# A change to a kernel

A Trainium2 kernel in Tile. Each change is traced through the code before it is run; then its result is given, and at the end why.

## The inputs

From the reference program:

~~~python
kernel_name = 'mk_flamingo_gated_d4_seqx_r8_5b54b5'
~~~

The reference program's inputs, by name, type and shape:

~~~text
x: float32 [32, 128, 128]
ctx_2048: float32 [32, 128, 256]
itok_Bx1_68_817: int32 [32, 1]
mask_BxS2_ik0: int32 [32, 128]
mask_BxS2_if0: int32 [32, 128]
g_xattn: float32 [4]
g_ffn: float32 [4]
L0_xattn_b: float32 [128]
L0_ffn_w1_w: float32 [512, 128]
L0_ffn_w1_s: float32 [512]
L0_ffn_w2_w: float32 [512, 128]
L0_ffn_w2_s: float32 [512]
L0_ffn_h1_w: float32 [512, 512]
L0_ffn_h1_s: float32 [512]
L0_ffn_h2_w: float32 [512, 512]
L0_ffn_h2_s: float32 [512]
L0_ffn_w3_w: float32 [128, 512]
L0_ffn_w3_s: float32 [128]
L1_xattn_w_qkv: float32 [384, 128]
L1_xattn_w_proj: float32 [128, 128]
L1_xattn_b_proj: float32 [128]
L1_ffn_g1: float32 [128]
L1_ffn_g2: float32 [128]
L1_ffn_w_down: float32 [128, 64]
L1_ffn_wq: float32 [64, 64]
L1_ffn_wk: float32 [64, 64]
L1_ffn_wv: float32 [64, 64]
L1_ffn_w_up: float32 [64, 128]
L1_ffn_router_w: float32 [128, 8]
L1_ffn_w1: float32 [8, 128, 256]
L1_ffn_w2: float32 [8, 256, 128]
L1_ffn_w3: float32 [8, 128, 256]
L2_xattn_b: float32 [1]
L2_ffn_gamma: float32 [128]
L2_ffn_beta: float32 [128]
L2_ffn_Wg: float32 [8, 128]
L2_ffn_bg: float32 [8]
L2_ffn_W1: float32 [8, 512, 128]
L2_ffn_b1: float32 [8, 512]
L2_ffn_W2: float32 [8, 128, 512]
L2_ffn_b2: float32 [8, 128]
L3_xattn_W_in: float32 [128, 128]
L3_xattn_b_in: float32 [128]
L3_xattn_g_res: float32 [128]
L3_xattn_g_init: float32 [256]
L3_ffn_w_gate: float32 [512, 128]
L3_ffn_w_up: float32 [512, 128]
L3_ffn_w_down: float32 [128, 512]
~~~

## The kernel

This version passes the check below. Parts that the changes do not touch are left out, as marked.

~~~python
import math
from contextlib import ExitStack
from itertools import chain
import ml_dtypes
import numpy as np
import concourse.bass as bass
import concourse.tile as tile
from concourse import mybir
from concourse._compat import with_exitstack
F32 = mybir.dt.float32
F32R = mybir.dt.float32r
BF = mybir.dt.bfloat16
# ... lines 13 to 18 left out
P = 128
NB = 4
E = 8
SLOTS = 512
CAP = 4096
D = 128
EPS = 1e-5
MORE = (2 * CAP - E) // SLOTS
BLOCKS = E * CAP // SLOTS + MORE + 1
MAGIC = 12582912.0
class _Cols:
    def __init__(self, **widths):
        self.at, self.n = {}, 0
        for name, w in widths.items():
            self.at[name] = (self.n, w)
            self.n += w
    def __call__(self, t, name, parts=slice(None)):
        a, w = self.at[name]
        return t[parts, a : a + w]
CST = _Cols(
# ... lines 39 to 42 left out
COL = _Cols(
    s1=4, s2=4, h1s=4, h2s=4, w3s=1, g1=1, g2=1, gamma=1, beta=1, g_res=1, b=1,
)
ROW = _Cols(g_init=128, b_proj=128, b_in=128, bg=8, gates=8, b=1)
W0 = _Cols(w1=512, w2=512, h1=2048, h2=2048, w3=512)
WA = _Cols(qkv=384, proj=128, down=64, q=64, qs=64, k=64, ks=64, v=64, up=128, router=8)
# ... lines 49 to 72 left out
):
    nc = tc.nc
    B = x.shape[0]
    NG = B // NB
    cp = ctx.enter_context(tc.tile_pool(name="const", bufs=1))
    row = cp.tile([P, ROW.n], F32, name="row")
# ... lines 79 to 83 left out
    col = cp.tile([P, COL.n], F32, name="col")
# ... lines 85 to 87 left out
    dram = ctx.enter_context(tc.tile_pool(name="stacks", bufs=1, space=DRAM))
    xs = []
# ... lines 90 to 100 left out
    wa = cp.tile([P, WA.n], F32, name="wa")
# ... lines 102 to 109 left out
    ones = CST(cst, "ones")
# ... lines 111 to 113 left out
    ones_row = ones[0:1, :]
# ... lines 115 to 119 left out
    n_units_seen, n_avs = [0], [0]
    bias0 = cp.tile([P, B], F32, name="bias0")
# ... lines 122 to 124 left out
    bias2 = cp.tile([P, B], F32, name="bias2")
# ... lines 126 to 134 left out
    with tc.tile_pool(name="prep", bufs=1) as pp, tc.tile_pool(name="prep_ps", bufs=2, space=PSUM) as ppp:
        for name, bias in (("bias0", bias0), ("bias2", bias2)):
# ... lines 137 to 139 left out
            tp = ppp.tile([3 * B, P], BF, tag="tp", name=f"tp_{name}")
# ... lines 141 to 154 left out
        sq = pool.tile([P, NB, D], F32, tag="scr", name="sq")
# ... lines 156 to 159 left out
    def layernorm(pool, a, tag="y", bufs=None, halves=False):
        s = pool.tile([P, NB], F32, tag="st", name="s")
        nc.vector.tensor_reduce(s, a, AX.X, ALU.add)
        nc.vector.tensor_scalar(s, s, -1.0 / D, None, ALU.mult)
        xc = pool.tile([P, NB, D], F32, tag="scr", name="xc")
        nc.vector.tensor_tensor(xc, a, bc(s), ALU.add)
        r = rms_scale(pool, xc)
        y = pool.tile([P, NB, D], F32, tag=tag, name="y", bufs=bufs)
        if halves:
            for e in range(2):
                nc.vector.tensor_tensor(
                    y[:, :, 64 * e : 64 * (e + 1)].rearrange("p b (h d) -> p b h d", d=8),
                    xc.rearrange("p b (h e d) -> p e b h d", e=2, d=8)[:, e],
                    r[:, :, None, None].to_broadcast([P, NB, 8, 8]), ALU.mult,
                )
        else:
            nc.vector.tensor_tensor(y, xc, bc(r), ALU.mult)
        return y
    def transposed(psum, a, n=D, bufs=None):
        tp = psum.tile([P, NB, P], F32, tag="tp", name="tp", bufs=bufs)
        for b in range(NB):
            nc.tensor.transpose(tp[:n, b, :], a[:, b, :], ident)
        return tp[:n]
    def flat(a):
        return a.rearrange("p b s -> p (b s)")
    def add_gated(xg, i, res):
        nc.vector.scalar_tensor_tensor(flat(xg), flat(res), gates[:, i : i + 1], flat(xg), ALU.mult, ALU.add)
    def augmented(pool, src, H, dv, tag, engine):
        va = pool.tile([P, NB, H, dv + 1], F32, tag=tag, name=tag, bufs=3)
        engine(va[:, :, :, 0:dv], src.rearrange("p b (h d) -> p b h d", h=H))
        nc.gpsimd.memset(va[:, :, :, dv : dv + 1], 1.0)
        return va
    def parts_of(pool, src, H, name, query, scale=None):
        n = src.shape[0]
        d = n // H
        hml = pool.tile([P, 3, NB * P], BF, tag="hml", name="hml")[:n]
        whole = pool.tile([P, NB * P], F32, tag="whole", name="whole", bufs=1)[:n]
        rest = pool.tile([P, NB * P], F32, tag="rest", name="rest", bufs=1)[:n]
        if scale is None:
            nc.scalar.copy(whole, src)
        else:
            nc.scalar.mul(whole, src, scale)
        nc.gpsimd.tensor_copy(hml[:, 0], whole)
        nc.vector.tensor_tensor(rest, whole, hml[:, 0], ALU.subtract)
        nc.gpsimd.tensor_copy(hml[:, 1], rest)
        nc.vector.tensor_tensor(hml[:, 2], rest, hml[:, 1], ALU.subtract)
        if query:
            t = dram.tile([d, 3, H, NB * P], BF, name=name)
            for c in range(3):
                nc.sync.dma_start(out=t[:, c].rearrange("d h n -> h d n"), in_=hml[:, c])
        else:
            t = dram.tile([H, d, 3, 3 * NB * P], BF, name=name)
            nc.sync.dma_start(
                out=t.rearrange("h d a n -> (h d) a n"),
# ... lines 214 to 248 stand in the diff
                        out=dst.rearrange("p m b k -> p (m b k)"),
                        in_=src[:, None, :].to_broadcast([3 * self.d, 3, 4 * NB * P]),
                    )
                else:
                    src = parts.rearrange("(h e) d a (c n) -> e (d a c) h n", e=self.halves, n=NB * P)[e]
# ... lines 254 to 260 stand in the diff
                    in_=rows[:, None, :].to_broadcast([3, 4, NB * P]),
# ... lines 262 to 273 stand in the diff
                self.turn(self.AHEAD)
                next(before, None)
# ... lines 276 to 281 stand in the diff
            place = self.place.pop(0)
            ready = bool(self.afters)
            for do in to_finish + place:
                do()
            to_finish.clear()
            if len(self.todo) > ahead:
                self.todo[0][0]()
            if self.last:
                _, products, after = self.last
                products()
                if after:
# ... lines 293 to 316 stand in the diff
            if n_keys == 1:
                return [[(2 * bp, 0), (2 * bp + 1, 0)]]
            return [[(2 * bp + i, 0), (2 * bp + i, 1)] for i in range(2)]
        def product(dst, stat, mov, b, start, whole):
            n = r.halves
            for h in range(4):
                for e in range(n):
                    rows = slice(0, P if whole and e == n - 1 else 96)
# ... lines 325 to 328 left out
        def unit(u):
            state = {}
            def maxima(bp):
                if bp == 0:
                    if u not in loaded:
                        loaded[u] = r.loads(g, q, keys, u)
                    if u + 1 < n_units:
# ... lines 336 to 342 stand in the diff
                    sc = psum.tile([P, 2, 512], F32, tag="sc", name="sc", bufs=2)
                    for i, (b, c) in enumerate(halves):
                        if causal:
                            nc.tensor.matmul(
                                sc[:, i].rearrange("p (h k) -> p h k", h=4), lhsT=ident_b,
                                rhs=CBF(cbf, "causal")[:, None, :].to_broadcast([P, 4, P]),
                                start=True, stop=False, skip_group_check=True,
                            )
                        product(sc[:, i], dq, ks[c], b, not causal, False)
# ... lines 352 to 368 left out
            def placed(negp, dq):
                tp = psum.tile([48, P], BF, tag="tp", name="tpn")
                nc.tensor.transpose(tp, negp.rearrange("p c x -> p (c x)"), ident_b)
                rows = pool.tile([48, P], BF, tag="mrows", name="mrows")
                nc.vector.tensor_copy(rows, tp)
                first = 4 * (r.halves - 1)
                nc.sync.dma_start(
                    out=dq[96:99, first : first + 4].rearrange("p h b q -> p (h b) q"), in_=rows
                )
            def weights(bp):
                dq, ks = loaded[u]
                state[bp] = []
                for halves in tiles_of(bp):
# ... lines 382 to 388 stand in the diff
                        nc.gpsimd.affine_select(
                            out=heads, in_=heads, pattern=[[0, 8], [1, P]], compare_op=ALU.is_ge, fill=0.0,
                            base=0, channel_multiplier=-1,
                        )
                    state[bp].append((halves, w))
# ... lines 394 to 400 stand in the diff
                        for h in range(4):
                            nc.tensor.matmul(
                                av[32 * h : 32 * h + dv + 1, b * P : (b + 1) * P],
                                lhsT=values[c][:, b, 4 * u + h, :], rhs=w[:, i, h, :],
                                start=c == 0, stop=c == n_keys - 1,
                            )
                ot = pool.tile([P, NB, P], F32, tag="ot", name="ot", bufs=1)
                nc.scalar.copy(flat(ot), av)
                to_finish.append(lambda: normalized(ot))
            def normalized(ot):
                tp = psum.tile([P, NB, 4, 32], F32, tag="tp", name="tpo")
# ... lines 412 to 425 left out
    class Routes:
        def __init__(self, keep, name):
            self.name = name
            self.slot = keep.tile([P, NG, 2, NB], I32, name=f"slot_{name}")
            self.weight = keep.tile([P, NG, 2, NB], F32, name=f"weight_{name}")
            self.total = keep.tile([P, E], BF, name=f"total_{name}")
            nc.vector.memset(self.total, 0.0)
            self.room = by_expert.pop()
        def rows(self):
# ... lines 435 to 439 left out
        def take(self, pool, psum, g, logits, rows, gate, eps):
# ... lines 441 to 473 left out
            pos = psum.tile([P, NB, E], F32, tag="tp", name="pos")
# ... lines 475 to 500 left out
            cnt = psum.tile([E, 1], F32, tag="tp", name="cnt")
# ... lines 502 to 507 left out
            pe = psum.tile([1, 2, E], F32, tag="tp", name="pe")
# ... lines 509 to 516 left out
            row = pool.tile([1, 3, n], F32, tag="row", name="row", bufs=1)
# ... lines 518 to 527 left out
        def run(self, pool, psum, weights, cols, turned, hidden, n_f, finish):
# ... lines 529 to 539 left out
            def load(i):
                block, e = static(i) if i < E else dynamic(i - E)
                w = pool.tile([P, cols.n], F32, tag="w", name="w", bufs=3)
                nc.sync.dma_start(out=w, in_=weights[e].rearrange("o p n -> (o p) n"))
                xt = pool.tile([P, SLOTS // P, D], F32, tag="xt", name="xt", bufs=3)
                ins = nc.sync.dma_start(
                    out=xt.rearrange("p c d -> p (c d)"), in_=self.room[block].rearrange("o p n -> (o p) n")
                )
                self.apart(ins, "tiles", "no two tiles share a block")
                return block, w, xt
            def first(i):
                block, w, xt = loaded.pop(i)
                xT = pool.tile([P, SLOTS], F32, tag="xT", name="xT")
                turned(xT, flat(transposed(psum, xt)))
                return block, w, hidden(w, xT)
            def second(block, w, hid):
                y = psum.tile([P, SLOTS], F32, tag="y", name="ye", bufs=1)
                w2 = cols(w, "w2").rearrange("p (f d) -> p f d", d=D)
# ... lines 558 to 566 left out
                self.apart(ins, "tiles", "no two tiles share a block")
# ... lines 568 to 570 left out
            hid, done = first(0), None
            for i in range(n):
                if i + 2 < n:
                    loaded[i + 2] = load(i + 2)
                after = first(i + 1) if i + 1 < n else None
                if done:
                    third(*done)
                done = second(*hid)
                hid = after
            third(*done)
        def fetch(self, pool, g):
            got = pool.tile([P, 2, NB, D], F32, tag="got", name="got")
            for b in range(NB):
                for k in range(2):
                    nc.gpsimd.indirect_dma_start(
                        out=got[:, k, b, :], out_offset=None, in_=self.rows(),
                        in_offset=bass.IndirectOffsetOnAxis(ap=self.slot[:, g, k, b : b + 1], axis=0),
                    )
            return got
        def add(self, g, got):
            for b in range(NB):
                for k in range(2):
                    nc.vector.scalar_tensor_tensor(
# ... lines 594 to 609 stand in the diff
        avs = []
        for i in range(bufs):
# ... lines 612 to 754 stand in the diff
                nc.vector.tensor_tensor(h, y, bc(rms_scale(pool, y)), ALU.mult)
# ... lines 756 to 762 stand in the diff
                yield
                rot = {}
# ... lines 765 to 775 stand in the diff
                        ts.append(t)
                    r = flat(ts[0])
# ... lines 778 to 799 stand in the diff
                    )
                x1 = pool.tile([P, NB, D], F32, tag="x1", name="x1", bufs=1)
                nc.vector.tensor_tensor(x1, po, y, ALU.add)
                add_gated(xs[g], 5, x1)
                yield
# ... lines 805 to 818 stand in the diff
                nc.scalar.mul(xT, tp, COL(col, "g2"))
            def swiglu(w, xT):
                hid = pool.tile([P, 2, SLOTS], F32, tag="hid", name="hid", bufs=3)
                for f in range(2):
                    fs = slice(f * P, (f + 1) * P)
                    p1 = psum.tile([P, SLOTS], F32, tag="h", name="p1", bufs=4)
                    nc.tensor.matmul(p1, lhsT=E1(w, "w1")[:, fs], rhs=xT, start=True, stop=True)
                    p3 = psum.tile([P, SLOTS], F32, tag="h", name="p3", bufs=4)
                    nc.tensor.matmul(p3, lhsT=E1(w, "w3")[:, fs], rhs=xT, start=True, stop=True)
                    sil = pool.tile([P, SLOTS], F32, tag="sil", name="sil", bufs=3)
                    nc.scalar.activation(sil, p1, AF.Silu)
                    nc.vector.tensor_tensor(hid[:, f, :], p3, sil, ALU.mult)
                return hid
            def finish(yT, w, y):
                nc.scalar.copy(yT, y)
            routes1.run(pool, psum, e1_d, E1, turned, swiglu, 2, finish)
# ... lines 835 to 842 stand in the diff
                    gots[0] = routes1.fetch(pool, 0)
                if g + 1 < NG:
                    gots[g + 1] = routes1.fetch(pool, g + 1)
                routes1.add(g, gots.pop(g))
                y = layernorm(pool, xs[g], halves=True)
                yield
# ... lines 849 to 858 stand in the diff
                yield
                yn = layernorm(pool, y, tag="yn", bufs=2)
                add_gated(xs[g], 6, y)
                yield
                fT = pool.tile([P, NB, P], F32, tag="fT", name="fT", bufs=1)
                nc.vector.tensor_scalar(
                    flat(fT), flat(transposed(psum, yn)), COL(col, "gamma"), COL(col, "beta"), ALU.mult, ALU.add
                )
                pl = psum.tile([P, NB, 8], F32, tag="tp", name="pl")
                for b in range(NB):
                    nc.tensor.matmul(pl[:, b, :], lhsT=fT[:, b, :], rhs=wg, start=True, stop=False)
                    nc.tensor.matmul(
                        pl[:, b, :], lhsT=ones_row, rhs=ROW(row, "bg", slice(0, 1)), start=False, stop=True
# ... lines 872 to 878 stand in the diff
                nc.vector.tensor_scalar(xT, tp, COL(col, "gamma"), COL(col, "beta"), ALU.mult, ALU.add)
            def gelu(w, xT):
                hid = pool.tile([P, 4, SLOTS], F32, tag="hid", name="hid", bufs=3)
                for f in range(4):
                    ph = psum.tile([P, SLOTS], F32, tag="h", name="ph", bufs=4)
                    nc.tensor.matmul(
                        ph, lhsT=E2(w, "w1")[:, f * P : (f + 1) * P], rhs=xT, start=True, stop=True
                    )
                    nc.scalar.activation(hid[:, f, :], ph, AF.Gelu, bias=E2(w, "b1")[:, f : f + 1])
# ... lines 888 to 891 left out
    w3 = load_weights(ctx, W3, w3_d, W3.at, "w3")
    with ExitStack() as stack:
        pool = stack.enter_context(tc.tile_pool(name="x3", bufs=2))
        psum = stack.enter_context(tc.tile_pool(name="x3_ps", bufs=2, space=PSUM))
# ... lines 896 to 905 left out
        for g in range(NG):
# ... lines 907 to 913 left out
            for b in range(NB):
                at = g * NB + b
# ... lines 916 to 918 left out
        after = routes2.fetch(pool, 0)
        for g in range(NG):
            bs = slice(g * NB, (g + 1) * NB)
            got = after
            after = routes2.fetch(pool, g + 1) if g + 1 < NG else None
# ... lines 924 to 966 left out
        stack.enter_context(nc.allow_low_precision(reason="small integers, exact in bfloat16"))
        pool, psum = mlp_pools(stack, "f3")
# ... lines 969 to 983 left out
            t = pool.tile([P, 512], F32, tag="wt", name="wt")
# ... lines 985 to 1007 left out
            tp = psum.tile([P, NB, P], BF, tag="tp", name="tpq")
# ... lines 1009 to 1021 left out
                sil = pool.tile([P, 512], F32, tag="sil", name="sil")
# ... lines 1023 to 1034 left out
                tp = psum.tile([P, 4, P], BF, tag="tp", name="tph")
# ... lines 1036 to 1045 left out
            t = pool.tile([P, NB, D], F32, tag="scr", name="t")
# ... lines 1047 to 1063 left out
    parts = dict(
        ident=np.eye(P), cosq=0.5 * cos, sinq=0.5 * sin, cosk=cos, sink=sin,
        iota_s=np.tile(p, (P, 1)), decay=decay, tri=tri, ones=np.ones((P, P)), iota_p=p[:, None],
        rev=np.tile(8 - np.arange(8), (P, 1)), room=np.tile(CAP * np.arange(E) - 1, (P, 1)),
    )
    cst = np.concatenate([np.asarray(parts[n], np.float32) for n in CST.at], axis=1)
    later = np.where(p[None, :] > p[:, None], -1e30, 0.0)
    parts = dict(
        ident=np.eye(P), ones=np.ones((P, P)),
        causal=later, tri=tri,
    )
# ... lines 1075 to 1088 left out
    row = np.concatenate([
        i["L3_xattn_g_init"][:D], i["L1_xattn_b_proj"], i["L3_xattn_b_in"], i["L2_ffn_bg"],
        i["g_xattn"], i["g_ffn"], i["L2_xattn_b"],
    ])
# ... lines 1093 to 1096 left out
        ctx_kT=ctx[:, :, :D].transpose(2, 0, 1),
# ... lines 1098 to 1103 left out
        col=pack(
            COL, s1=column(i["L0_ffn_w1_s"]), s2=column(i["L0_ffn_w2_s"]), h1s=column(i["L0_ffn_h1_s"]),
            h2s=column(i["L0_ffn_h2_s"]), w3s=column(i["L0_ffn_w3_s"]),
             g1=column(i["L1_ffn_g1"]), g2=column(i["L1_ffn_g2"]),
            gamma=column(i["L2_ffn_gamma"]), beta=column(i["L2_ffn_beta"]), g_res=column(i["L3_xattn_g_res"]),
            b=column(i["L0_xattn_b"]),
        ),
        row=row,
        w0=pack(
            W0, w1=i["L0_ffn_w1_w"].T, w2=i["L0_ffn_w2_w"].T, h1=by_chunk(i["L0_ffn_h1_w"].T),
            h2=by_chunk(i["L0_ffn_h2_w"].T), w3=by_chunk(i["L0_ffn_w3_w"].T),
        ),
        wa=pack(
            WA, qkv=i["L1_xattn_w_qkv"].T, proj=i["L1_xattn_w_proj"].T, down=i["L1_ffn_w_down"],
            q=i["L1_ffn_wq"], qs=swapped(i["L1_ffn_wq"]), k=i["L1_ffn_wk"],
            ks=swapped(i["L1_ffn_wk"]), v=i["L1_ffn_wv"], up=i["L1_ffn_w_up"], router=i["L1_ffn_router_w"],
        ),
# ... lines 1121 to 1132 left out
        w3=pack(
            W3, w_in=i["L3_xattn_W_in"].T, gate=i["L3_ffn_w_gate"].T, up=i["L3_ffn_w_up"].T,
            down=by_chunk(i["L3_ffn_w_down"].T),
        ),
        wg=i["L2_ffn_Wg"].T,
    )
def kernel(**inputs):
# ... lines 1140 to 1143 left out
    for name, a in _layout({k: np.asarray(v) for k, v in inputs.items()}).items():
        a = np.ascontiguousarray(a)
        arrays[f"in_{name}_dram"] = a
        args.append(nc.dram_tensor(f"in_{name}_dram", a.shape, mybir.dt.from_np(a.dtype), kind="ExternalInput").ap())
    args.append(nc.dram_tensor("out_0_dram", inputs["x"].shape, F32, kind="ExternalOutput").ap())
# ... lines 1149 to 1152 left out
~~~

## The check

Each version is built for the chip and then run in the instruction-level simulator with its race detector on. The run must end, and the outputs must be finite and agree with the reference within bounds. A version can fail by a data race, a semaphore race, a deadlock, NaN or inf, wrong values, a read of memory that it has not written, or a refusal by the build. The simulator fills memory that was never written with NaN and refuses most reads of bytes that still belong to an earlier tile. Tile gives a tile its slot at its first write; tiles of one tag take their slots in the order in which the code first writes them, while other ready work may be reordered; a deadlock over slots is found when the kernel is built. The race detector takes semaphore waits and drains, with what follows from them, as order. Queue order serves between TensorE's matmuls and transposes, except in the row-tile case below; on another engine it does not order a compute instruction's write after an earlier compute instruction's read, whatever the distance. It also counts as data races, when nothing orders them, two engines on one PSUM bank and 32-partition quadrant, reads included; two matmuls from different row tiles of one tiling mode into one bank and quadrant; and two Pool instructions in which different Q7 cores both read or both write the same 16 partitions, the cores being counted from each operand's start partition. A wait on an engine's compute instruction covers its earlier compute instructions. Most reads of SBUF or PSUM bytes last written under another tensor's name are refused, padding included.

## Change 1, to the kernel above

~~~diff
--- before.py
+++ after.py
@@ -214,35 +214,38 @@
                 in_=hml.rearrange("p c n -> p (c n)")[:, None, :].to_broadcast([n, 3, 3 * NB * P]),
             )
         return t
+    class Slots:
+        def __init__(self, pool, name, n, blocks=4, ones=(96, 99)):
+            self.at, self.tiles, self.readied = 0, [], {}
+            for i in range(n):
+                t = pool.tile([P, blocks, NB, P], BF, name=f"stack_{name}{i}", bufs=1)
+                eng = nc.vector if i % 2 == 0 else nc.gpsimd
+                rows = t.rearrange("p m b k -> p (m b k)")
+                eng.memset(rows, 0.0)
+                if ones:
+                    eng.memset(rows[ones[0] : ones[1]], 1.0)
+                self.tiles.append(t)
+        def ready(self, rows, value):
+            for i in range(len(self.tiles)):
+                self.readied.setdefault(i, []).append((rows, value))
+        def take(self):
+            i = self.at % len(self.tiles)
+            self.at += 1
+            for rows, value in self.readied.pop(i, []):
+                nc.gpsimd.memset(self.tiles[i].rearrange("p m b k -> p (m b k)")[rows], value)
+            return self.tiles[i]
     class Stacks:
-        N = 5
-        def __init__(self, pool, psum, avs, H, d, n_keys, bias=None):
-            self.pool, self.psum, self.avs, self.bias = pool, psum, avs, bias
+        def __init__(self, H, d, queries, keys, bias=None, readied=()):
+            self.bias, self.slots, self.readied = bias, [queries] + keys, readied
             self.H, self.halves = H, max(1, d // 8)
             self.d = d // self.halves
-            self.blocks = 4 * self.halves
-            self.slots, self.ahead = {}, {}
-            for n in ["q"] + [f"k{i}" for i in range(n_keys)]:
-                tiles = []
-                for i in range(self.N):
-                    t = pool.tile([P, self.blocks, NB, P], BF, name=f"stack_{n}{i}", bufs=1)
-                    eng = nc.vector if i % 2 == 0 else nc.gpsimd
-                    rows = t.rearrange("p m b k -> p (m b k)")
-                    eng.memset(rows, 0.0)
-                    if n == "q" and bias:
-                        eng.memset(rows[64:96], 1.0)
-                    if n != "q":
-                        eng.memset(rows[96:99], 1.0)
-                    tiles.append(t)
-                self.slots[n] = [0, tiles]
+            self.ahead = {}
         def load(self, n, parts, at, group):
-            slot = self.slots[n]
-            t = slot[1][slot[0] % self.N]
-            slot[0] += 1
+            t = self.slots[n].take()
             heads = slice(0, 9 * self.d)
             for e in range(self.halves):
                 dst = t[heads, 4 * e : 4 * (e + 1)]
-                if n == "q":
+                if n == 0:
                     first = (self.H * e + 4 * at) * NB * P
                     src = parts.rearrange("d c h n -> (d c) (h n)")[:, first : first + 4 * NB * P]
                     nc.sync.dma_start(
@@ -254,7 +257,7 @@
                     nc.sync.dma_start(
                         out=dst.rearrange("p m b k -> p m (b k)"), in_=src[:, 4 * at : 4 * (at + 1)]
                     )
-            if n != "q" and self.bias:
+            if n and self.bias:
                 rows = bias_rows[self.bias][:, group * NB * P : (group + 1) * NB * P]
                 nc.sync.dma_start(
                     out=t[72:75, 0:4].rearrange("p m b k -> p m (b k)"),
@@ -262,12 +265,15 @@
                 )
             return t
         def loads(self, group, q, keys, at):
-            return self.load("q", q, at, group), [self.load(f"k{i}", k, at, group) for i, k in enumerate(keys)]
+            for slots, rows, value in self.readied:
+                slots.ready(rows, value)
+            self.readied = ()
+            return self.load(0, q, at, group), [self.load(i + 1, k, at, group) for i, k in enumerate(keys)]
     to_place, to_finish = [], []
     class Pipe:
-        AHEAD = 5
+        AHEAD = 4
         def __init__(self):
-            self.todo, self.last, self.afters, self.place = [], None, [], [[], []]
+            self.todo, self.last, self.afters, self.place, self.fill = [], None, [], [[]], []
         def run(self, parts, before, after):
             for weights, products in parts:
                 self.todo.append([weights, products, None])
@@ -276,6 +282,13 @@
             self.todo[-1][2] = after
             for _ in before:
                 pass
+        @staticmethod
+        def advance(queue):
+            if queue:
+                try:
+                    next(queue[0])
+                except StopIteration:
+                    queue.pop(0)
         def turn(self, ahead):
             self.place.append(to_place[:])
             to_place.clear()
@@ -293,24 +306,23 @@
                     self.afters.append(after())
             self.last = self.todo.pop(0) if len(self.todo) > ahead else None
             if ready:
-                try:
-                    next(self.afters[0])
-                except StopIteration:
-                    self.afters.pop(0)
+                self.advance(self.afters)
+            self.advance(self.fill)
         def drain(self):
             while self.todo or self.last:
                 self.turn(0)
             for do in to_finish:
                 do()
             to_finish.clear()
-            for after in self.afters:
-                for _ in after:
-                    pass
-    def attention(r, g, q, keys, values, o, following=None, causal=False):
-        pool, psum = r.pool, r.psum
-        dv = values[0].shape[-1] - 1
+            while self.afters:
+                self.advance(self.afters)
+            while self.fill:
+                self.advance(self.fill)
+    def attention(banks, r, g, q, keys, values, o, following=None, causal=False):
+        pool, psum, avs, n_weights = banks
         n_keys = len(keys)
         n_units = r.H // 4
+        dv = values[0].shape[-1] - 1
         loaded = r.ahead
         r.ahead = {}
         def tiles_of(bp):
@@ -336,7 +348,7 @@
                         loaded[u + 1] = r.loads(g, q, keys, u + 1)
                     state["mx"] = pool.tile([P, 4, NB], F32, tag="mx", name="mx")
                 elif u == n_units - 1 and following is not None:
-                    r.ahead[0] = r.loads(g + 1, *following(), 0)
+                    following()
                 dq, ks = loaded[u]
                 mx = state["mx"]
                 for halves in tiles_of(bp):
@@ -382,7 +394,7 @@
                     sc = psum.tile([P, 2, 512], F32, tag="sc", name="sct", bufs=2)
                     for i, (b, c) in enumerate(halves):
                         product(sc[:, i], ks[c], dq, b, True, True)
-                    w = pool.tile([P, 2, 4, P], F32, tag="w", name="w", bufs=4 * n_keys)
+                    w = pool.tile([P, 2, 4, P], F32, tag="w", name="w", bufs=n_weights)
                     nc.scalar.activation(w.rearrange("p i h k -> p i (h k)"), sc, AF.Exp)
                     if causal:
                         heads = w.rearrange("p i h q -> p (i h) q")
@@ -394,7 +406,7 @@
             def products(bp):
                 if bp == 0:
                     return
-                av = r.avs[n_avs[0] % len(r.avs)]
+                av = avs[n_avs[0] % len(avs)]
                 n_avs[0] += 1
                 for halves, w in state[0] + state[1]:
                     for i, (b, c) in enumerate(halves):
@@ -594,16 +606,24 @@
                         xs[g][:, b, :], got[:, k, b, :], self.weight[:, g, k, b : b + 1], xs[g][:, b, :],
                         ALU.mult, ALU.add,
                     )
-    def attention_layer(before, attend, after):
-        for _ in before(0):
+    class Layer:
+        def __init__(self, stacks, before, given, after, causal=False):
+            self.stacks, self.before, self.given, self.after, self.causal = stacks, before, given, after, causal
+        def begin(self, g):
+            q, keys, _, _ = self.given(g)
+            self.stacks.ahead[0] = self.stacks.loads(g, q, keys, 0)
+    def attend(pipe, banks, jobs):
+        layer, g = jobs[0]
+        for _ in layer.before(g):
             pass
-        pipe = Pipe()
-        for g in range(NG):
-            pipe.run(attend(g), before(g + 1) if g + 1 < NG else iter(()), lambda g=g: after(g))
+        for i, (layer, g) in enumerate(jobs):
+            then, n = jobs[i + 1] if i + 1 < len(jobs) else (None, None)
+            parts = attention(
+                banks, layer.stacks, g, *layer.given(g), (lambda: then.begin(n)) if then else None, layer.causal
+            )
+            pipe.run(parts, then.before(n) if then else iter(()), lambda layer=layer, g=g: layer.after(g))
         pipe.drain()
-    def following(at, g, keys):
-        return (lambda: (at[g + 1][0], keys(g + 1))) if g + 1 < NG else None
-    def attention_pools(stack, name, bufs=2):
+    def attention_pools(stack, name, bufs, n_weights):
         pool = stack.enter_context(tc.tile_pool(name=name, bufs=2))
         stack.enter_context(nc.allow_low_precision(reason="exact parts"))
         psum = stack.enter_context(tc.tile_pool(name=f"{name}_ps", bufs=bufs, space=PSUM))
@@ -612,143 +632,152 @@
             av = psum.tile([P, 512], F32, name=f"av{i}", bufs=1)
             nc.vector.memset(av, 0.0)
             avs.append(av)
-        return pool, psum, avs
+        return pool, psum, avs, n_weights
     def mlp_pools(stack, name):
         pool = stack.enter_context(tc.tile_pool(name=name, bufs=2))
         psum = stack.enter_context(tc.tile_pool(name=f"{name}_ps", bufs=2, space=PSUM))
         return pool, psum
     def values_of(pool, g):
-        v = pool.tile([P, NB, D], F32, tag="v", name="v")
+        v = pool.tile([P, NB, D], F32, tag="v", name="v", bufs=1)
         nc.sync.dma_start(out=v, in_=ctx_all[g * NB : (g + 1) * NB, :, D:].rearrange("b s d -> s b d"))
         return v
     ctx_keys = []
     by_expert = [dram.tile([BLOCKS, P, SLOTS // P * D], F32, name=f"by_expert{i}") for i in range(2)]
+    clear = [(t, n) for t in by_expert[::-1] for n in range(0, BLOCKS, 4)]
+    routes1 = Routes(cp, "r1")
     with ExitStack() as stack:
         w0 = load_weights(stack, W0, w0_d, W0.at, "w0")
-        pool, psum, avs = attention_pools(stack, "a0", 1)
+        banks = attention_pools(stack, "s1", 1, 6)
+        pool = banks[0]
         mlp = stack.enter_context(tc.tile_pool(name="f0", bufs=1))
         psum_h = stack.enter_context(tc.tile_pool(name="f0_ps", bufs=2, space=PSUM))
-        stacks = Stacks(pool, psum, avs, 16, 8, 1, "bias0")
-        at0 = {}
-        h1 = W0(w0, "h1").rearrange("p (c o) -> p c o", c=4)
-        h2 = W0(w0, "h2").rearrange("p (c o) -> p c o", c=4)
-        w3 = W0(w0, "w3").rearrange("p (c o) -> p c o", c=4)
-        zeros = mlp.tile([P, SLOTS // P * D], F32, name="zeros")
-        nc.gpsimd.memset(zeros, 0.0)
-        clear = [(t, n) for t in by_expert for n in range(0, BLOCKS, 4)]
-        def before(g):
-            y = layernorm(pool, xs[g])
-            kT = pool.tile([P, NB * P], F32, tag="kT", name="kT", bufs=1)
-            nc.sync.dma_start(out=kT, in_=ctx_kT[:, g * NB : (g + 1) * NB, :])
-            yield
-            q = parts_of(pool, flat(transposed(psum, y)), 16, f"q0_{g}", True, 8 ** -0.5)
-            k = parts_of(pool, kT, 16, f"k0_{g}", False)
-            ctx_keys.append(k)
-            va = augmented(pool, values_of(pool, g), 16, 8, "va", nc.gpsimd.tensor_copy)
-            o = pool.tile([P, NB, D], F32, tag="o", name="o", bufs=3)
-            at0[g] = q, k, va, o
-        def attend(g):
-            q, k, va, o = at0[g]
-            return attention(stacks, g, q, [k], [va], o, following(at0, g, lambda n: [at0[n][1]]))
-        def cleared():
-            if clear:
-                t, n = clear.pop(0)
-                nc.sync.dma_start(
-                    out=t[n : n + 4].rearrange("n p m -> p n m"),
-                    in_=zeros[:, None, :].to_broadcast([P, 4, SLOTS // P * D]),
-                )
-        def after(g):
-            add_gated(xs[g], 0, at0.pop(g)[-1])
-            y = layernorm(pool, xs[g])
-            yield
-            xT = mlp.tile([P, NB * P], F32, tag="xT", name="xT")
-            nc.vector.tensor_copy(xT, flat(transposed(psum, y)))
-            h = mlp.tile([P, 4, 512], F32, tag="h", name="h", bufs=3)
-            for f in range(4):
-                fs = slice(f * P, (f + 1) * P)
-                p1 = psum_h.tile([P, 512], F32, tag="h", name="p1")
-                nc.tensor.matmul(p1, lhsT=W0(w0, "w1")[:, fs], rhs=xT, start=True, stop=True)
-                p2 = psum_h.tile([P, 512], F32, tag="h", name="p2")
-                nc.tensor.matmul(p2, lhsT=W0(w0, "w2")[:, fs], rhs=xT, start=True, stop=True)
-                sil = mlp.tile([P, 512], F32, tag="sil", name="sil", bufs=2)
-                nc.scalar.activation(sil, p1, AF.Silu, scale=COL(col, "s1")[:, f : f + 1])
-                nc.vector.scalar_tensor_tensor(
-                    h[:, f, :], p2, COL(col, "s2")[:, f : f + 1], sil, ALU.mult, ALU.mult
-                )
-                if f % 2:
-                    cleared()
-                    yield
-            for wt, sc in ((h1, "h1s"), (h2, "h2s")):
-                hn = mlp.tile([P, 4, 512], F32, tag="h", name="hn", bufs=3)
+        class psum:
+            @staticmethod
+            def tile(shape, dtype, tag=None, name=None, bufs=None):
+                return psum_h.tile(shape, dtype, tag="h", name=name)
+        pipe = Pipe()
+        queries = Slots(pool, "q", 4, ones=(64, 96))
+        keys0, keys1 = Slots(pool, "k", 4), Slots(pool, "l", 4)
+        def layer0():
+            stacks = Stacks(16, 8, queries, [keys0], "bias0")
+            at = {}
+            h1 = W0(w0, "h1").rearrange("p (c o) -> p c o", c=4)
+            h2 = W0(w0, "h2").rearrange("p (c o) -> p c o", c=4)
+            w3 = W0(w0, "w3").rearrange("p (c o) -> p c o", c=4)
+            zeros = mlp.tile([P, SLOTS // P * D], F32, name="zeros")
+            nc.gpsimd.memset(zeros, 0.0)
+            def cleared():
+                if clear:
+                    t, n = clear.pop(0)
+                    nc.sync.dma_start(
+                        out=t[n : n + 4].rearrange("n p m -> p n m"),
+                        in_=zeros[:, None, :].to_broadcast([P, 4, SLOTS // P * D]),
+                    )
+            def before(g):
+                y = layernorm(pool, xs[g], bufs=3)
+                kT = pool.tile([P, NB * P], F32, tag="xT", name="kT", bufs=1)
+                nc.sync.dma_start(out=kT, in_=ctx_kT[:, g * NB : (g + 1) * NB, :])
+                yield
+                q = parts_of(pool, flat(transposed(psum, y)), 16, f"q0_{g}", True, 8 ** -0.5)
+                k = parts_of(pool, kT, 16, f"k0_{g}", False)
+                ctx_keys.append(k)
+                va = augmented(pool, values_of(pool, g), 16, 8, "va", nc.gpsimd.tensor_copy)
+                o = pool.tile([P, NB, D], F32, tag="o", name="o", bufs=3)
+                at[g] = q, [k], [va], o
+            def mlp0(g):
+                y = layernorm(pool, xs[g], bufs=3)
+                yield
+                xT = mlp.tile([P, NB * P], F32, tag="xT", name="xT")
+                nc.vector.tensor_copy(xT, flat(transposed(psum, y)))
+                h = mlp.tile([P, 4, 512], F32, tag="h", name="h", bufs=2)
                 for f in range(4):
-                    ph = psum_h.tile([P, 512], F32, tag="h", name="ph")
-                    for c in range(4):
-                        nc.tensor.matmul(
-                            ph, lhsT=wt[:, c, f * P : (f + 1) * P], rhs=h[:, c, :], start=c == 0, stop=c == 3
-                        )
-                    nc.scalar.activation(hn[:, f, :], ph, AF.Gelu, scale=COL(col, sc)[:, f : f + 1])
+                    fs = slice(f * P, (f + 1) * P)
+                    p1 = psum_h.tile([P, 512], F32, tag="h", name="p1")
+                    nc.tensor.matmul(p1, lhsT=W0(w0, "w1")[:, fs], rhs=xT, start=True, stop=True)
+                    p2 = psum_h.tile([P, 512], F32, tag="h", name="p2")
+                    nc.tensor.matmul(p2, lhsT=W0(w0, "w2")[:, fs], rhs=xT, start=True, stop=True)
+                    sil = mlp.tile([P, 512], F32, tag="sil", name="sil", bufs=2)
+                    nc.scalar.activation(sil, p1, AF.Silu, scale=COL(col, "s1")[:, f : f + 1])
+                    nc.vector.scalar_tensor_tensor(
+                        h[:, f, :], p2, COL(col, "s2")[:, f : f + 1], sil, ALU.mult, ALU.mult
+                    )
                     if f % 2:
                         cleared()
                         yield
-                h = hn
-            po = psum_h.tile([P, NB * P], F32, tag="h", name="po")
-            for c in range(4):
-                nc.tensor.matmul(po, lhsT=w3[:, c, :], rhs=h[:, c, :], start=c == 0, stop=c == 3)
-            t = mlp.tile([P, NB, P], F32, tag="t", name="t")
-            nc.scalar.mul(flat(t), po, COL(col, "w3s"))
-            add_gated(xs[g], 4, transposed(psum, t))
-        attention_layer(before, attend, after)
-        while clear:
-            cleared()
-    with ExitStack() as stack:
-        pool, psum, avs = attention_pools(stack, "a1")
-        stacks = Stacks(pool, psum, avs, 16, 8, 2)
-        qkv = WA(wa, "qkv")
-        at1 = {}
-        def before(g):
-            y = layernorm(pool, xs[g], bufs=1)
-            yield
-            xT = pool.tile([P, NB, P], F32, tag="xT", name="xT", bufs=1)
-            nc.scalar.copy(xT, transposed(psum, y))
-            yield
-            pq = psum.tile([P, NB, P], F32, tag="tp", name="pq")
-            nc.tensor.matmul(flat(pq), lhsT=qkv[:, 0:128], rhs=flat(xT), start=True, stop=True)
-            q = parts_of(pool, flat(pq), 16, f"q1_{g}", True, 8 ** -0.5)
-            pk = psum.tile([P, NB, P], F32, tag="tp", name="pk")
-            nc.tensor.matmul(flat(pk), lhsT=qkv[:, 128:256], rhs=flat(xT), start=True, stop=True)
-            k = parts_of(pool, flat(pk), 16, f"k1_{g}", False)
-            yield
-            pv = psum.tile([P, NB, D], F32, tag="tp", name="pv")
-            for b in range(NB):
-                nc.tensor.matmul(pv[:, b, :], lhsT=xT[:, b, :], rhs=qkv[:, 256:384], start=True, stop=True)
-            va = augmented(pool, pv, 16, 8, "va", nc.scalar.copy)
-            vc = augmented(pool, values_of(pool, g), 16, 8, "vc", nc.gpsimd.tensor_copy)
-            o = pool.tile([P, NB, D], F32, tag="o", name="o", bufs=3)
-            at1[g] = q, k, va, vc, o
-        def attend(g):
-            q, k, va, vc, o = at1[g]
-            return attention(stacks, g, q, [ctx_keys[g], k], [vc, va], o, following(at1, g, lambda n: [ctx_keys[n], at1[n][1]]))
-        def after(g):
-            o = at1.pop(g)[-1]
-            oT = pool.tile([P, NB, P], F32, tag="oT", name="oT", bufs=1)
-            nc.scalar.copy(oT, transposed(psum, o))
-            yield
-            po = psum.tile([P, NB, D], F32, tag="tp", name="po")
-            for b in range(NB):
-                nc.tensor.matmul(po[:, b, :], lhsT=oT[:, b, :], rhs=WA(wa, "proj"), start=True, stop=False)
-                nc.tensor.matmul(
-                    po[:, b, :], lhsT=ones_row, rhs=ROW(row, "b_proj", slice(0, 1)), start=False, stop=True
-                )
-            add_gated(xs[g], 1, po)
-            yield
-        attention_layer(before, attend, after)
-    routes1 = Routes(cp, "r1")
-    with ExitStack() as outer:
-        with ExitStack() as stack:
-            pool, psum, avs = attention_pools(stack, "a1f")
-            stacks = Stacks(pool, psum, avs, 16, 4, 1)
-            at1f = {}
+                for wt, sc in ((h1, "h1s"), (h2, "h2s")):
+                    hn = mlp.tile([P, 4, 512], F32, tag="h", name="hn", bufs=2)
+                    for f in range(4):
+                        ph = psum_h.tile([P, 512], F32, tag="h", name="ph")
+                        for c in range(4):
+                            nc.tensor.matmul(
+                                ph, lhsT=wt[:, c, f * P : (f + 1) * P], rhs=h[:, c, :], start=c == 0, stop=c == 3
+                            )
+                        nc.scalar.activation(hn[:, f, :], ph, AF.Gelu, scale=COL(col, sc)[:, f : f + 1])
+                        cleared()
+                        yield
+                    h = hn
+                po = psum_h.tile([P, NB * P], F32, tag="h", name="po")
+                for c in range(4):
+                    nc.tensor.matmul(po, lhsT=w3[:, c, :], rhs=h[:, c, :], start=c == 0, stop=c == 3)
+                t = pool.tile([P, NB, P], F32, tag="scr", name="t")
+                nc.scalar.mul(flat(t), po, COL(col, "w3s"))
+                add_gated(xs[g], 4, transposed(psum, t))
+                done.add(g)
+            def after(g):
+                add_gated(xs[g], 0, at.pop(g)[-1])
+                pipe.fill.append(mlp0(g))
+                yield
+            return Layer(stacks, before, lambda g: at[g], after)
+        done = set()
+        def layer1():
+            stacks = Stacks(16, 8, queries, [keys0, keys1], readied=[(queries, slice(64, 96), 0.0)])
+            qkv = WA(wa, "qkv")
+            at = {}
             def before(g):
+                while g not in done:
+                    pipe.advance(pipe.fill)
+                y = layernorm(pool, xs[g], bufs=3)
+                yield
+                xT = pool.tile([P, NB, P], F32, tag="xT", name="xT", bufs=1)
+                nc.scalar.copy(xT, transposed(psum, y))
+                yield
+                pq = psum.tile([P, NB, P], F32, name="pq")
+                nc.tensor.matmul(flat(pq), lhsT=qkv[:, 0:128], rhs=flat(xT), start=True, stop=True)
+                q = parts_of(pool, flat(pq), 16, f"q1_{g}", True, 8 ** -0.5)
+                yield
+                pk = psum.tile([P, NB, P], F32, name="pk")
+                nc.tensor.matmul(flat(pk), lhsT=qkv[:, 128:256], rhs=flat(xT), start=True, stop=True)
+                k = parts_of(pool, flat(pk), 16, f"k1_{g}", False)
+                yield
+                pv = psum.tile([P, NB, D], F32, name="pv")
+                for b in range(NB):
+                    nc.tensor.matmul(pv[:, b, :], lhsT=xT[:, b, :], rhs=qkv[:, 256:384], start=True, stop=True)
+                va = augmented(pool, pv, 16, 8, "va", nc.scalar.copy)
+                vc = augmented(pool, values_of(pool, g), 16, 8, "vc", nc.gpsimd.tensor_copy)
+                o = pool.tile([P, NB, D], F32, tag="o", name="o", bufs=3)
+                at[g] = q, [ctx_keys[g], k], [vc, va], o
+            def after(g):
+                o = at.pop(g)[-1]
+                oT = pool.tile([P, NB, P], F32, tag="oT", name="oT", bufs=1)
+                nc.scalar.copy(oT, transposed(psum, o))
+                yield
+                po = psum.tile([P, NB, D], F32, name="po")
+                for b in range(NB):
+                    nc.tensor.matmul(po[:, b, :], lhsT=oT[:, b, :], rhs=WA(wa, "proj"), start=True, stop=False)
+                    nc.tensor.matmul(
+                        po[:, b, :], lhsT=ones_row, rhs=ROW(row, "b_proj", slice(0, 1)), start=False, stop=True
+                    )
+                add_gated(xs[g], 1, po)
+                done.add(8 + g)
+                yield
+            return Layer(stacks, before, lambda g: at[g], after)
+        def layer1f():
+            cleared = [(keys1, slice(i, i + 32), 0.0) for i in (32, 64)]
+            stacks = Stacks(16, 4, queries, [keys1], readied=cleared)
+            at = {}
+            def before(g):
+                while 8 + g not in done:
+                    pipe.advance(pipe.afters)
                 y = layernorm(pool, xs[g], bufs=3)
                 yield
                 h = pool.tile([P, NB, D], F32, tag="scr", name="h")
@@ -756,7 +785,7 @@
                 yield
                 hT = pool.tile([P, NB, P], F32, tag="scr", name="hT")
                 nc.scalar.mul(hT, transposed(psum, h), COL(col, "g1"))
-                pc = psum.tile([P, NB, P], F32, tag="tp", name="pc")
+                pc = psum.tile([P, NB, P], F32, name="pc")
                 nc.tensor.matmul(flat(pc)[0:64], lhsT=WA(wa, "down"), rhs=flat(hT), start=True, stop=True)
                 cT = pool.tile([64, NB, P], F32, tag="cT", name="cT", bufs=1)
                 nc.scalar.copy(cT, pc[0:64])
@@ -765,11 +794,11 @@
                 for n in "qk":
                     ts = []
                     for wn, tab in ((n, "cos"), (n + "s", "sin")):
-                        pr = psum.tile([P, NB, P], F32, tag="tp", name="pr")[0:64]
+                        pr = psum.tile([P, NB, P], F32, name="pr")[0:64]
                         nc.tensor.matmul(
                             flat(pr), lhsT=WA(wa, wn, slice(0, 64)), rhs=flat(cT), start=True, stop=True
                         )
-                        t = pool.tile([64, NB, P], F32, tag="rt", name="rt")
+                        t = pool.tile([P, NB, P], F32, tag="scr", name="rt")[0:64]
                         nc.vector.tensor_tensor(
                             t, pr, CST(cst, tab + n)[0:64, None, :].to_broadcast([64, NB, P]), ALU.mult
                         )
@@ -778,22 +807,19 @@
                     nc.gpsimd.tensor_tensor(r, flat(ts[0]), flat(ts[1]), ALU.add)
                     rot[n] = parts_of(pool, r, 16, f"{n}1f_{g}", n == "q")
                     yield
-                pv = psum.tile([P, NB, P], F32, tag="tp", name="pv")
+                pv = psum.tile([P, NB, P], F32, name="pv")
                 for b in range(NB):
                     nc.tensor.matmul(
                         pv[:, b, 0:64], lhsT=cT[:, b, :], rhs=WA(wa, "v", slice(0, 64)), start=True, stop=True
                     )
                 va = augmented(pool, pv[:, :, 0:64], 16, 4, "va", nc.scalar.copy)
                 o = pool.tile([P, NB, 64], F32, tag="o", name="o", bufs=3)
-                at1f[g] = rot["q"], rot["k"], va, o, y
-            def attend(g):
-                q, k, va, o, _ = at1f[g]
-                return attention(stacks, g, q, [k], [va], o, following(at1f, g, lambda n: [at1f[n][1]]), causal=True)
+                at[g] = rot["q"], [rot["k"]], [va], o, y
             def after(g):
-                _, _, _, o, y = at1f.pop(g)
+                _, _, _, o, y = at.pop(g)
                 oT = pool.tile([64, NB, P], F32, tag="oT", name="oT", bufs=1)
                 nc.scalar.copy(oT, transposed(psum, o, 64))
-                po = psum.tile([P, NB, D], F32, tag="tp", name="po")
+                po = psum.tile([P, NB, D], F32, name="po")
                 for b in range(NB):
                     nc.tensor.matmul(
                         po[:, b, :], lhsT=oT[:, b, :], rhs=WA(wa, "up", slice(0, 64)), start=True, stop=True
@@ -805,14 +831,17 @@
                 t = pool.tile([P, NB, D], F32, tag="ta", name="t")
                 nc.vector.tensor_tensor(t, x1, bc(rms_scale(pool, x1)), ALU.mult)
                 yield
-                tT = pool.tile([P, NB, P], F32, tag="tT", name="tT", bufs=1)
+                tT = pool.tile([P, NB, P], F32, tag="scr", name="tT")
                 nc.scalar.mul(tT, transposed(psum, t), COL(col, "g2"))
-                pl = psum.tile([P, NB, 8], F32, tag="tp", name="pl")
+                pl = psum.tile([P, NB, 8], F32, name="pl")
                 for b in range(NB):
                     nc.tensor.matmul(pl[:, b, :], lhsT=tT[:, b, :], rhs=WA(wa, "router"), start=True, stop=True)
                 routes1.take(pool, psum, g, pl, t, 5, 0.0)
                 yield
-            attention_layer(before, attend, after)
+            return Layer(stacks, before, lambda g: at[g][:4], after, causal=True)
+        layers = layer0(), layer1(), layer1f()
+        attend(pipe, banks, [(layer, g) for layer in layers for g in range(NG)])
+    with ExitStack() as outer:
         with ExitStack() as stack:
             pool, psum = mlp_pools(stack, "f1")
             def turned(xT, tp):
@@ -835,8 +864,12 @@
     routes2 = Routes(cp, "r2")
     with ExitStack() as outer:
         with ExitStack() as stack:
-            pool, psum, avs = attention_pools(stack, "a2")
-            stacks = Stacks(pool, psum, avs, 8, 16, 1, "bias2")
+            banks = attention_pools(stack, "a2", 2, 4)
+            pool, psum, _, _ = banks
+            pipe = Pipe()
+            stacks = Stacks(
+                8, 16, Slots(pool, "q2", 4, 8, (64, 96)), [Slots(pool, "k2", 4, 8)], "bias2"
+            )
             at2, gots = {}, {}
             def before(g):
                 if g == 0:
@@ -849,10 +882,7 @@
                 q = parts_of(pool, flat(transposed(psum, y)), 16, f"q2_{g}", True, 0.25)
                 va = augmented(pool, values_of(pool, g), 8, 16, "va", nc.gpsimd.tensor_copy)
                 o = pool.tile([P, NB, D], F32, tag="o", name="o", bufs=3)
-                at2[g] = q, va, o
-            def attend(g):
-                q, va, o = at2[g]
-                return attention(stacks, g, q, [ctx_keys[g]], [va], o, following(at2, g, lambda n: [ctx_keys[n]]))
+                at2[g] = q, [ctx_keys[g]], [va], o
             def after(g):
                 add_gated(xs[g], 2, at2.pop(g)[-1])
                 y = layernorm(pool, xs[g], tag="y2", bufs=1)
@@ -872,7 +902,7 @@
                     )
                 routes2.take(pool, psum, g, pl, yn, 6, 1e-8)
                 yield
-            attention_layer(before, attend, after)
+            attend(pipe, banks, [(Layer(stacks, before, lambda g: at2[g], after), g) for g in range(NG)])
         with ExitStack() as stack:
             pool, psum = mlp_pools(stack, "f2")
             def turned(xT, tp):
~~~

### Trace

**Step 1. The hunks, in order.**
- `Slots`: 4 persistent stack tiles per name (bf16, `[P, blocks, 4, 128]`), a rotating `take`, and deferred Pool memsets through `ready`.
- `Stacks`: takes shared `queries` and `keys` slots; N goes from 5 to 4; `readied` is applied at a layer's first `loads`.
- `Pipe`: AHEAD 5 to 4, place delay 2 turns to 1, new `fill` queue, `advance`, `drain`.
- `attention`: `banks` argument, `following()` callback, `w` bufs = `n_weights`.
- `Layer`/`attend`: one pipe over several layers.
- Layers 0, 1 and 1f share pool `s1`; side work gets PSUM from `psum_h` tag "h"; several SBUF tags are merged (`scr`, `xT`, `y`); `routes1` and `clear` move up.
- Layer 2: 4 slots, 8 blocks, `n_weights` 4.

**Step 2. Are four stack slots enough with AHEAD = 4?** Each queue item is one (unit, bp). Item t is appended, then turn t runs. `if len(self.todo) > ahead: self.todo[0][0]()` first holds at t=4 (length 5), so the weights of item j run at turn j+4. Unit u has items 2u and 2u+1, so its last stack read is at turn 2u+5. Unit u's slot is taken in maxima(0) of unit u-1, before turn 2u-2. Unit u+4 takes the same slot before turn 2u+6, after turn 2u+5. First trip: unit 0 is read last at turn 5 and unit 4 takes its slot before turn 6 or later (unit 4 begins a group, so its load comes in maxima of item 7). Middle: unit 5 is last read at turn 15, and unit 9 takes before turn 16. The fit is exact and the program order is right. In the drain no takes remain.

**Step 3. Is the max row placed in time?** The unit's max is complete in item 2u+1. `self.place` starts as `[[]]`, so turn 2u+1 pushes the list and pops the earlier one, and turn 2u+2 runs it. Weights need `dq[96:99]` at turn 2u+4. For the last unit the first drain turn places it, and place runs before weights. Closed by `for do in to_finish + place`.

**Step 4. What do stale rows hold when a slot changes layer?** Layer 0: q rows 0:72 loaded, 72:96 ones, k rows 72:75 bias. Layer 1 readies `(queries, slice(64, 96), 0.0)`, then loads 0:72. `keys0` keeps bias parts in 72:75, but the q rows there are 0; a finite value times 0 is 0. `keys1` is 0 in 72:96. Layer 1f has d=4 and loads 0:36. q rows 36:72 keep layer 1 data, and `keys1` rows 32:96 are cleared first, then 32:36 loaded. The product over 36:96 is zero. Rows 96:99 of keys remain ones; q rows 96:99 are rewritten by placement. `readied` is applied only at layer 1's first `loads`, after layer 0's last take; every index gets its own entry, and `take` pops it after step 2's last read, so no layer 0 unit sees the cleared row early.

**Step 5. Do these Pool memsets race?** Starts 32 and 64 with 32 partitions are legal. An initial Pool memset starts at partition 0, so another Q7 core covers the same partitions. The new memset comes after matmuls that read the slot, and those follow the first memset; Tile gives both dependencies, so semaphores stand between them.

**Step 6. Does `w` with 6 buffers suffice for layer 1?** With two keys, `tiles_of` gives 2 tiles per bp. Unit at turn T: 2; T+1: 4; T+2: the next unit's bp 0 makes 6, then `products` frees 4. The seventh tile comes at T+3. With one key the peak is 3, under 6 and 4.

**Step 7. Can the `while ... not in done` loops spin on an empty queue?** CAP = 4096 tokens suggests B = 32 and NG = 8, which agrees with `done.add(8 + g)`. Layer 0 `after(g)` is created at turn 8g+12 and first advanced at 8g+13, which appends `mlp0(g)` to `fill`. Layer 1 `before(g)` starts after turn 56+8g, so for g=0: 13 against 56; for g=7: 69 against 112. `mlp0(g)` is therefore queued. Layer 1 `after(g)` is first advanced at 77+8g and needs two advances; 1f's `before(g)` starts after 120+8g. Neither loop spins.

**Step 8. Is `given(n)` ready at `begin`?** It is called in item 7's maxima, after 7 `next(before)` calls. Layer 1 needs 5, 1f needs 6. Layer 2 has 4 items, so 3 calls; its `before` shows one yield in the printed lines, so 2 calls fill `at2`. The lambda on `then, n` is called within its own iteration.

**Step 9. Merged tags: can one of them deadlock?**
- `scr` has 2 slots. 1f holds `h` across one yield, after turn 8k+1 until after turn 8k+2. The `after` steps of layers 1 and 1f fall on turns 5, 6 and 7 mod 8, and `fill` is empty by then, since `before(7)` of layer 1 forces it at 112. `rt` makes two live tiles within one step; `tT` and `t` live within theirs.
- `y`, 3 slots: 1f's y(g), made after turn t0, is read at t0+21; y(g+3) is made after t0+24. By then `mlp0` no longer allocates there.
- `xT`, 1 slot: `kT` is consumed before layer 1's first `xT`.
- `va`, 3 slots: made in job j-1, last read at 8j+12; the third later one comes at 8j+17 or after. Layer 2: 4j+8 against 4j+9.
- `h`, 2 slots: `hn` reads its predecessor only.

**Step 10. PSUM.** In `s1`: `sc` 2 × 2 banks, `av0` 1, `tp` 1, `psum_h` 2, total 8. Layer 2: 4 + 2 + 2 = 8. No generator keeps a `psum_h` tile across a yield. `take` had two `tp` slots in the old 1f and has two `h` slots now; its inner lines are left out. With dv=4 the `av` bank keeps finite old rows that the heads do not use.

**Step 11. Clearing of the expert rooms.** `clear` has 2 × 20 = 40 entries, built before `by_expert.pop()`. `mlp0` calls `cleared()` 2 + 8 = 10 times per group, so 40 entries are gone by group 3, before any 1f `take`. The removed `while clear` loses nothing.

**Step 12. SBUF space.** Stacks 12 × 4 = 48 KiB, `w` 24, `w0` 22, `f0` 24, `xs` 16, the shown remaining tags of `s1` about 60, constants about 11: roughly 205 of the 208 KiB that the Trainium skill's SBUF page gives as usable. The widths of `CST` and the tiles inside `take` are left out, so the byte total cannot be formed. It stays the open risk of a refusal.

**Step 13. Weighing.** Slot, weight and queue counts all close, several of them exactly. The riskiest new access is the load of unit u+4 over unit u's stack, closed by `self.todo[0][0]()` at turn 2u+5 before the take at 2u+6. Space is the residual doubt. The forecast is a pass.

Verdict before the run: it passes the check (chance of passing: 74 in 100).

### Result

The version passed the check. It also gave the right result on a Trainium2 chip.

## Why change 1 passed

A near version produced NaN or inf:

~~~text
NonfiniteError: by_expert1_141 has 4224 nan elements, 6.4453125%
~~~

From that version to this one:

~~~diff
--- before.py
+++ after.py
@@ -236,6 +236,6 @@
             return self.tiles[i]
     class Stacks:
-        def __init__(self, H, d, queries, keys, bias=None):
-            self.bias, self.slots = bias, [queries] + keys
+        def __init__(self, H, d, queries, keys, bias=None, readied=()):
+            self.bias, self.slots, self.readied = bias, [queries] + keys, readied
             self.H, self.halves = H, max(1, d // 8)
             self.d = d // self.halves
@@ -266,4 +266,7 @@
             return t
         def loads(self, group, q, keys, at):
+            for slots, rows, value in self.readied:
+                slots.ready(rows, value)
+            self.readied = ()
             return self.load(0, q, at, group), [self.load(i + 1, k, at, group) for i, k in enumerate(keys)]
     to_place, to_finish = [], []
@@ -641,4 +644,5 @@
     ctx_keys = []
     by_expert = [dram.tile([BLOCKS, P, SLOTS // P * D], F32, name=f"by_expert{i}") for i in range(2)]
+    clear = [(t, n) for t in by_expert[::-1] for n in range(0, BLOCKS, 4)]
     routes1 = Routes(cp, "r1")
     with ExitStack() as stack:
@@ -663,5 +667,4 @@
             zeros = mlp.tile([P, SLOTS // P * D], F32, name="zeros")
             nc.gpsimd.memset(zeros, 0.0)
-            clear = [(t, n) for t in by_expert for n in range(0, BLOCKS, 4)]
             def cleared():
                 if clear:
@@ -728,10 +731,8 @@
         done = set()
         def layer1():
-            stacks = Stacks(16, 8, queries, [keys0, keys1])
+            stacks = Stacks(16, 8, queries, [keys0, keys1], readied=[(queries, slice(64, 96), 0.0)])
             qkv = WA(wa, "qkv")
             at = {}
             def before(g):
-                if g == 0:
-                    queries.ready(slice(64, 96), 0.0)
                 while g not in done:
                     pipe.advance(pipe.fill)
@@ -772,10 +773,8 @@
             return Layer(stacks, before, lambda g: at[g], after)
         def layer1f():
-            stacks = Stacks(16, 4, queries, [keys1])
+            cleared = [(keys1, slice(i, i + 32), 0.0) for i in (32, 64)]
+            stacks = Stacks(16, 4, queries, [keys1], readied=cleared)
             at = {}
             def before(g):
-                if g == 0:
-                    keys1.ready(slice(32, 64), 0.0)
-                    keys1.ready(slice(64, 96), 0.0)
                 while 8 + g not in done:
                     pipe.advance(pipe.afters)
~~~

The easiest place to break is the zeroing of the expert rooms. `routes1 = Routes(cp, "r1")` now stands before layer 0, and its `self.room = by_expert.pop()` removes `by_expert1` from the list. In this version `clear = [(t, n) for t in by_expert[::-1] for n in range(0, BLOCKS, 4)]` stands one line earlier, so it names both rooms: BLOCKS = 64 + 15 + 1 = 80, 20 entries each, 40 in all. `mlp0` calls `cleared()` 2 + 8 = 10 times per group, so all entries are used by group 3, before any layer 1f `take`.

The near version built `clear` inside `layer0()`, after the pop, so it held only the other room's 20 entries. The message names `by_expert1`: 4224 of 65536 elements, one block of 512 rows of 128, with 33 rows NaN. Those are rows that no token reached and no zero filled; `load` reads the whole block. The list order is code, and the NaN fill of unwritten memory is the checker's stated rule.

The kernel before the change was protected by order: `clear` was built in the layer 0 block, and `routes1` was created only after the layer 1 block. Its `while clear:` loop also finished any rest. Here the ten calls per group make that loop unnecessary.

The trace in hindsight. The forecast was right. Step 11 decided the NaN: `clear` "built before `by_expert.pop()`", 40 entries, 10 per group. It did not spell out what a later build would lose.

Step 9 is false in "since `before(7)` of layer 1 forces it at 112". `mlp0` takes 12 advances, so eight groups take 96, from turn 13 to turn 108; the queue is empty before that loop looks, and nothing is forced. The `scr` conclusion stands.

Step 7 inferred NG = 8 from CAP. Step 10 rested on left-out lines for `take`, step 12 on the left-out `CST` widths; layer 2's `before`, used in step 8, is printed whole between the listing and the diff. The pass settles the space doubt and the slot deadlock doubt for the build.

To carry over. When a constructor that pops from a shared list is moved earlier, check every comprehension or loop over that list that now runs after the pop, and recount which buffers it still initialises before a whole-block read.
